# A change to a kernel

A Trainium2 kernel in raw Bass. Each change is traced through the code before it is run; then its result is given, and at the end why.

## The inputs

The reference program's inputs, by name, type and shape:

~~~text
L0_attn_inp: float32 [4, 2048, 512]
L0_attn_W_in: float32 [512, 2048]
L0_attn_conv_w: float32 [4, 1, 1024]
L0_attn_conv_b: float32 [1024]
L0_attn_W_x: float32 [1024, 32]
L0_attn_W_dt: float32 [1024, 1024]
L0_attn_b_dt: float32 [1024]
L0_attn_W_out: float32 [1024, 512]
L0_attn_A: float32 [1024, 16]
L0_attn_D: float32 [1024]
L0_ffn_W_r: float32 [512, 512]
L0_ffn_W_k: float32 [512, 512]
L0_ffn_W_v: float32 [512, 512]
L0_ffn_mu_r: float32 [512]
L0_ffn_mu_k: float32 [512]
~~~

## The kernel

This version passes the check below. Parts that the changes do not touch are left out, as marked.

~~~python
from contextlib import ExitStack
import concourse.bass as bass
from concourse import mybir
F32 = mybir.dt.float32
F32R = mybir.dt.float32r
ALU = mybir.AluOpType
ACT = mybir.ActivationFunctionType
P = 128
BATCH, SEQ, DM = 4, 2048, 512
DI, DS, KC = 1024, 16, 4
EPS = 1e-5
NB = DM // P
ND = DI // P
PAD_L, PAD_R = 1, 2
FT = 512
FJ = FT // P
FC = SEQ // FT
NX = FC
T = 256
TJ = T // P
TH = T + PAD_L + PAD_R
MC = SEQ // T
SG = 4
SD = 2
NG = DS // SG
NU = NG * ND
NC = 4
NX2 = 2
NH = 8
NM = 4
NL = 4
NA = 3
NP = 2
ROW = SEQ + PAD_L + PAD_R
def ffn_phase(nc, name, x_in, w_r, w_k, w_v, mu_r, mu_k, out, ahead, hT_pad=None):
# ... lines 36 to 38 left out
    with ExitStack() as ctx:
        def sb(n, shape, dt=F32):
            return ctx.enter_context(nc.sbuf_tensor(f"{name}_{n}", shape, dt))
        def sem(n):
            return ctx.enter_context(nc.semaphore(f"{name}_{n}"))
# ... lines 44 to 47 left out
        half = sb("half", [P, FJ])
# ... lines 49 to 76 left out
        ps_kr = [ctx.enter_context(nc.psum_tensor(f"{name}_ps_kr{n}", [P, 512], F32)) for n in range(2)]
        ps_v = [ctx.enter_context(nc.psum_tensor(f"{name}_ps_v{n}", [P, 512], F32)) for n in range(FJ)]
        ps_t = [ctx.enter_context(nc.psum_tensor(f"{name}_ps_t{n}", [P, 512], F32)) for n in range(2)]
# ... lines 80 to 126 left out
        W_ORDER = (1, 0, 2)
        def groups(nth, of=range(NB)):
            return [(NB * nth + o, W_ORDER[nth], o) for o in of]
        def over_chunks(eng, prologue, body):
            if prologue:
                prologue()
            for b in range(BATCH - 1):
                for c in range(FC):
                    body(b, c, FC * b + c, 0)
            for c in range(FC):
                body(BATCH - 1, c, FC * (BATCH - 1) + c, FC - c)
        def norms_before_2(i, left):
            return 2 * i + 3 - {1: 2, 2: 1}.get(left, 0)
        @block.sync
        def _(sp):
# ... lines 142 to 162 left out
            def body(b, c, i, left):
# ... lines 164 to 172 left out
                if not mixer and left == 1:
# ... lines 174 to 176 left out
                    return
                sp.wait_ge(*((s_xs, i + 1) if mixer else (s_x1, FJ * (i + 1))))
                sp.dma_start(out_v[i], x[c][:, :, :]).then_inc(s_out, 16)
                if left == 0:
# ... lines 181 to 191 left out
        def _(pool):
            nc.gpsimd.memset(ident[:, :], 0.0).then_inc(s_id, 1)
            nc.gpsimd.memset(half[:, :], -0.5).then_inc(s_id, 1)
            pool.wait_ge(s_id, 2)
            nc.gpsimd.affine_select(out=ident[:, :], in_=ident[:, :], compare_op=ALU.not_equal, fill=1.0,
# ... lines 197 to 200 left out
            def power(which, k):
                pool.wait_ge(s_ve, k + 1)
                nc.gpsimd.tensor_tensor(rstd[:, which], ve[:, which], half[:, :], ALU.pow).then_inc(s_rs, 1)
            def shift(i, slot):
                pool.wait_ge(s_tc, NB * (i + 1))
                pool.wait_ge(s_prev, i + 1)
                pool.wait_ge(s_xr, i)
                nc.gpsimd.tensor_tensor(dsh[:, :, :], xhT[:, slot, :, 1:FT + 1], xhT[:, slot, :, 0:FT],
                                        ALU.subtract).then_inc(s_dsh, 1)
            def first_shift():
                pool.wait_ge(s_prev, 1)
                for f in range(NB):
                    pool.wait_ge(s_tc, f + 1)
                    nc.gpsimd.tensor_tensor(dsh[:, f, :], xhT[:, 0, f, 1:FT + 1], xhT[:, 0, f, 0:FT],
                                            ALU.subtract).then_inc(s_dsh0, 1)
            def prologue():
                power(0, 0)
                first_shift()
                power(0, 1)
                shift(1, 1)
                power(0, 2)
            def body(b, c, i, left):
                if left == 0 or left > 2:
                    shift(i + 2, c % 2)
                if mixer:
                    power(1, norms_before_2(i, left))
                if left == 0 or left > 3:
                    power(0, norms_before_2(i, left) + 1 if mixer else i + 3)
            over_chunks(pool, prologue, body)
        @block.scalar
        def _(act):
            def copy_weights(nth, of=range(NB)):
                for g, n, o in groups(nth, of):
                    act.wait_ge(s_wt, g + 1)
                    nc.scalar.activation(w_hi[:, n, o, :], ps_t[o % 2][:, :], ACT.Copy).then_inc(s_wh, 1)
            def first_high_xk():
                for f in range(NB):
                    act.wait_ge(s_mk, f + 1)
                    nc.scalar.activation(xk_hi[:, f, :], mix[:, f, :], ACT.Copy).then_inc(s_hi0, 1)
            def copy_xhT(i, slot, seq_start):
                if not (isinstance(i, int) and i < 2):
                    act.wait_ge(s_xr, i - 1)
                if seq_start:
                    nc.scalar.activation(xhT[:, slot, :, 0], ident[:, 0:NB], ACT.Copy, scale=0.0).then_inc(s_prev, 1)
                else:
                    act.wait_ge(s_tc, NB * i)
                    nc.scalar.activation(xhT[:, slot, :, 0], xhT[:, 1 - slot, :, FT], ACT.Copy).then_inc(s_prev, 1)
                for f in range(NB):
                    act.wait_ge(s_t, NB * i + f + 1)
                    nc.scalar.activation(xhT[:, slot, f, 1:FT + 1], ps_t[f % 2][:, :], ACT.Copy).then_inc(s_tc, 1)
            def high_xk(i):
                if not (isinstance(i, int) and i == 0):
                    act.wait_ge(s_kr, 2 * NB * i - NB)
                act.wait_ge(s_mk, NB * (i + 1))
                nc.scalar.activation(xk_hi[:, :, :], mix[:, :, :], ACT.Copy).then_inc(s_hi, 1)
            def high_xr(i):
                if not (isinstance(i, int) and i == 0):
                    act.wait_ge(s_kr, 2 * NB * i)
                act.wait_ge(s_mr, NB * (i + 1))
                nc.scalar.activation(xr_hi[:, :, :], mix[:, :, :], ACT.Copy).then_inc(s_hi, 1)
            def copy_k(i, tiles=range(NB)):
                for d in tiles:
                    act.wait_ge(s_kr, 2 * NB * i + d + 1)
                    nc.scalar.activation(ka[:, d, :], ps_kr[d % 2][:, :], ACT.Relu).then_inc(s_kre, 1)
                    act.wait_ge(s_kre, 2 * NB * i + d + 1)
                    nc.scalar.activation(ka[:, d, :], ka[:, d, :], ACT.Square).then_inc(s_sq, 1)
                    act.wait_ge(s_sq, NB * i + d + 1)
                    nc.scalar.activation(ka_hi[:, d, :], ka[:, d, :], ACT.Copy).then_inc(s_relu, 1)
            def copy_r(i, tiles):
                if not (isinstance(i, int) and i == 0):
                    act.wait_ge(s_x1, FJ * i)
                for j in tiles:
                    act.wait_ge(s_kr, 2 * NB * i + NB + j + 1)
                    nc.scalar.activation(rt[:, j, :], ps_kr[j % 2][:, :], ACT.Tanh, scale=0.5).then_inc(s_kre, 1)
            def second_norm(i, c):
                act.wait_ge(s_nb, i + 1)
                for j in range(FJ):
                    nc.scalar.activation(h2[:, j, :], x[c][:, j, :], ACT.Identity, bias=shift2[:, j:j + 1],
                                         scale=rstd[:, 1, j:j + 1]).then_inc(s_h2, 1)
            def add_second_norm(i, c):
                for j in range(FJ):
                    ins = nc.scalar.activation(x[c][:, j, :], x[c][:, j, :], ACT.Identity, bias=shift2[:, j:j + 1],
                                               scale=gain2[:, j:j + 1])
                ins.then_inc(s_xs, 1)
            def copy_h2T(i, blocks):
                for f in blocks:
                    act.wait_ge(s_t2, NB * i + f + 1)
                    nc.scalar.activation(h2T[:, f, 0:FT], ps_t[f % 2][:, :], ACT.Copy).then_inc(s_t2c, 1)
            def prologue():
                act.wait_ge(s_id, 3)
                copy_weights(0)
                copy_xhT(0, 0, True)
                first_high_xk()
                copy_weights(1, range(2))
                copy_k(0, range(2))
                high_xr(0)
                copy_weights(1, range(2, NB))
                copy_k(0, range(2, NB))
                copy_weights(2)
                copy_xhT(1, 1, False)
                copy_r(0, range(2))
                high_xk(1)
                copy_r(0, range(2, FJ))
                high_xr(1)
# ... lines 305 to 328 left out
        def _(dve):
            V = nc.vector
            def moments(src, j):
                V.bn_stats(out=stats[:, j, :], in_=src[:, j, :]).then_inc(s_st, 1)
            def statistics(which, k):
                st = 2 * FJ * k
                dve.wait_ge(s_st, st + FJ)
                V.memset(mark[:, :], 0.0)
                for j in range(FJ):
                    V.bn_aggr(out=mv[:, which, j, :], in_=stats[:, j, :]).then_inc(s_st, 1)
                dve.wait_ge(s_st, st + 2 * FJ)
                V.tensor_scalar(ve[:, which], mv[:, which, :, 1], EPS, None, ALU.add).then_inc(s_ve, 1)
                dve.wait_ge(s_rs, k + 1)
            def norm(which, src, dst, k, done, before):
                for j in range(FJ):
                    moments(src, j)
                statistics(which, k)
                before()
                for j in range(FJ):
                    V.tensor_scalar(dst[:, j, :], src[:, j, :], mv[:, which, j, 0:1], rstd[:, which, j:j + 1],
                                    ALU.subtract, ALU.mult).then_inc(done, 1)
            def norm1(i, slot, k, nth):
                dve.wait_ge(s_x[slot], 16 * nth)
                def free():
                    if not (isinstance(i, int) and i == 0):
                        dve.wait_ge(s_t, NB * i)
                norm(0, x[slot], hx, k, s_hx, free)
# ... lines 356 to 369 left out
            def mixed_k(i, slot):
                mixed(i, slot, 1, xk_lo, xk_hi, s_mk, s_xk)
            def mixed_r(i, slot):
                mixed(i, slot, 0, xr_lo, xr_hi, s_mr, s_xr)
            def split_k(i):
                for d in range(NB):
                    dve.wait_ge(s_relu, NB * i + d + 1)
                    V.tensor_tensor(ka_lo[:, d, :], ka[:, d, :], ka_hi[:, d, :].bitcast(F32),
                                    ALU.subtract).then_inc(s_ka, 1)
            def centre(half):
                for c in range(2 * half, 2 * half + 2):
                    dve.wait_ge(s_mean, c + 1)
                    for f in range(NB):
                        w = ahead.w_in[:, f, 512 * c:512 * (c + 1)]
                        ins = V.tensor_tensor(w, w, ps_kr[c % 2][:, :], ALU.subtract)
                    ins.then_inc(s_cen, 1)
            def split_weights(nth, of=range(NB)):
                for g, n, o in groups(nth, of):
                    dve.wait_ge(s_wh, g + 1)
                    V.tensor_tensor(w_lo[:, n, o, :], ps_t[o % 2][:, :], w_hi[:, n, o, :].bitcast(F32),
                                    ALU.subtract).then_inc(s_wc, 1)
            def first_mixed_k():
                dve.wait_ge(s_mu, 2 * 16)
                for f in range(NB):
                    dve.wait_ge(s_dsh0, f + 1)
                    V.scalar_tensor_tensor(out=mix[:, f, :], in0=dsh[:, f, :], scalar=mu[:, 1, f:f + 1],
                                           in1=xhT[:, 0, f, 0:FT], op0=ALU.mult, op1=ALU.add).then_inc(s_mk, 1)
                for f in range(NB):
                    dve.wait_ge(s_hi0, f + 1)
                    ins = V.tensor_tensor(xk_lo[:, f, :], mix[:, f, :], xk_hi[:, f, :].bitcast(F32), ALU.subtract)
                ins.then_inc(s_xk, 1)
# ... lines 401 to 451 left out
        def _(pe):
            M = nc.tensor
            def turn_weights(nth, of=range(NB)):
                for g, n, c in groups(nth, of):
                    if c == 0:
                        pe.wait_ge(s_w[n], 16)
                    if c >= 2 or nth == 2:
                        pe.wait_ge(s_wc, g - 1)
                    elif nth == 1:
                        pe.wait_ge(s_tc, NB - 1 + c)
                    for o in range(NB):
                        ins = M.transpose(ps_t[c % 2][:, o * P:(o + 1) * P],
                                          w_nat[n][:, o, c * P:(c + 1) * P], ident[:, :])
                    ins.then_inc(s_wt, 1)
            def turn(i, src, ready, done, copied_before, blocks=range(NB)):
                pe.wait_ge(ready, FJ * (i + 1))
                for f in blocks:
                    copied_before(f)
                    for j in range(FJ):
                        ins = M.transpose(ps_t[f % 2][:, j * P:(j + 1) * P], src[:, j, f * P:(f + 1) * P], ident[:, :])
                    ins.then_inc(done, 1)
            def turn1(i):
                def bank(f):
                    if f >= 2:
                        pe.wait_ge(s_tc, NB * i + f - 1)
                    elif isinstance(i, int) and i < 2:
                        pe.wait_ge(s_wc, (2 * i + 1) * NB - 1 + f)
                    elif mixer and not (isinstance(i, int) and i < 3):
                        pe.wait_ge(s_t2c, NB * (i - 2))
                    else:
                        pe.wait_ge(s_tc, NB * i)
                turn(i, hx, s_hx, s_t, bank)
            def turn2(i, blocks=range(NB)):
                def bank(f):
                    if f >= 2:
                        pe.wait_ge(s_t2c, NB * i + f - 1)
                    elif isinstance(i, int) and i >= BATCH * FC - 2:
                        pe.wait_ge(s_tc, NB * BATCH * FC)
                        if i == BATCH * FC - 1:
                            pe.wait_ge(s_t2c, NB * i)
                    else:
                        pe.wait_ge(s_tc, NB * (i + 3))
                turn(i, h2, s_h2, s_t2, bank, blocks)
            def bank_free(n, first):
                if not (first and n < 2):
                    pe.wait_ge(s_kre, n - 1)
            def split_product(ps, terms):
                last = len(terms) - 1
                for n, (a_hi, a_lo, b_hi, b_lo) in enumerate(terms):
                    M.matmul(ps, a_hi, b_lo, start=(n == 0), stop=False)
                    M.matmul(ps, a_hi, b_hi, start=False, stop=False)
                    ins = M.matmul(ps, a_lo, b_hi, start=False, stop=(n == last))
                return ins
            def k_products(i, tiles=range(NB)):
                pe.wait_ge(s_xk, i + 1)
                for d in tiles:
                    bank_free(2 * NB * i + d, isinstance(i, int) and i == 0 and d < 2)
                    o = slice(d * P, (d + 1) * P)
                    ins = split_product(ps_kr[d % 2][:, :], [
                        (w_hi[:, 1, f, o], w_lo[:, 1, f, o], xk_hi[:, f, :], xk_lo[:, f, :]) for f in range(NB)])
                    ins.then_inc(s_kr, 1)
            def r_products(i, tiles=range(FJ)):
                pe.wait_ge(s_xr, i + 1)
                for j in tiles:
                    bank_free(2 * NB * i + NB + j, False)
                    t = slice(j * P, (j + 1) * P)
                    ins = split_product(ps_kr[j % 2][:, :], [
                        (xr_hi[:, f, t], xr_lo[:, f, t], w_hi[:, 0, f, :], w_lo[:, 0, f, :]) for f in range(NB)])
                    ins.then_inc(s_kr, 1)
            def v_products(i, c):
                pe.wait_ge(s_ka, NB * (i + 1))
                if c == 0:
                    pe.wait_ge(s_xk, i + 2)
                else:
                    pe.wait_ge(s_vt, FJ * i)
                for j in range(FJ):
                    t = slice(j * P, (j + 1) * P)
                    ins = split_product(ps_v[j][:, :], [
                        (ka_hi[:, d, t], ka_lo[:, d, t], w_hi[:, 2, d, :], w_lo[:, 2, d, :]) for d in range(NB)])
                    ins.then_inc(s_v, 1)
            def prologue():
                pe.wait_ge(s_id, 3)
                turn_weights(0)
                turn1(0)
                turn_weights(1, range(2))
                k_products(0, range(2))
                turn_weights(1, range(2, NB))
                k_products(0, range(2, NB))
                turn_weights(2)
                turn1(1)
                r_products(0)
            def w_in_means(half):
                for c in range(2 * half, 2 * half + 2):
                    if half:
                        pe.wait_ge(s_cen, c - 1)
                    for f in range(NB):
                        ins = M.matmul(ps_kr[c % 2][:, :], mean_w[:, :], ahead.w_in[:, f, 512 * c:512 * (c + 1)],
                                       start=(f == 0), stop=(f == NB - 1))
                    ins.then_inc(s_mean, 1)
            def body(b, c, i, left):
# ... lines 552 to 557 left out
                if mixer and left == 1:
                    w_in_means(1)
                if left == 0 or left > 2:
                    turn1(i + 2)
                if left == 0 or left > 1:
                    k_products(i + 1)
                    r_products(i + 1, range(2))
                if mixer:
                    turn2(i, range(2))
                if left == 0 or left > 1:
                    r_products(i + 1, range(2, FJ))
                if mixer:
                    turn2(i, range(2, NB))
            over_chunks(pe, prologue, body)
def bcast(ap, n):
    return ap.unsqueeze(1).to_broadcast([ap.shape[0], n, ap.shape[1]])
def mixer_phase(nc, hT_pad, xs_in, ahead, w_dt, w_out, w_k, mu_r, mu_k, bc_dram, out):
    xs_v = xs_in.rearrange("b (c j p) d -> (b c) p j d", c=MC, p=P)
    out_v = out.rearrange("b (c j p) d -> (b c) p j d", c=MC, p=P)
    LAST = BATCH * MC - 1
    with ExitStack() as ctx:
        def sb(n, shape):
            return ctx.enter_context(nc.sbuf_tensor(f"mx_{n}", shape, F32))
        def sem(n):
            return ctx.enter_context(nc.semaphore(f"mx_{n}"))
# ... lines 583 to 585 left out
        w_out_sb = sb("w_out", [P, ND, DM])
        cw, cb, bdt, d_sb, a_sb = ahead.cw, ahead.cb, ahead.bdt, ahead.d, ahead.a
        hst = sb("hst", [P, ND, DS])
        hT = [ahead.hT0, sb("hT1", [P, NB, TH])]
        u = sb("u", [P, 2, ND, T])
        en = sb("en", [P, 2, T])
        dl = sb("dl", [P, NL, T])
        du = sb("du", [P, 2, T])
        gy = sb("gy", [P, 2, ND, T])
        bs = sb("bs", [P, NG, SG, T])
        cs = sb("cs", [P, NG, SG, T])
        bc = sb("bc", [2 * DS, T])
        dbu = sb("dbu", [P, NM, SG, T])
        hc = sb("hc", [P, NC, SD, T])
        hx = sb("hx", [P, NX2, SD, T])
        hp = sb("hp", [P, NH, SG - SD, T])
        xo = sb("xo", [P, TJ, DM])
        yt = sb("yt", [P, 2, T])
        ps_y = [ctx.enter_context(nc.psum_tensor(f"mx_ps_y{n}", [P, 512], F32)) for n in range(2)]
        ps_c = ctx.enter_context(nc.psum_tensor("mx_ps_c", [P, 512], F32))
        ps_da = [ctx.enter_context(nc.psum_tensor(f"mx_ps_da{n}", [P, SD, T], F32)) for n in range(NA)]
        ps_m = [ctx.enter_context(nc.psum_tensor(f"mx_ps_m{n}", [P, 512], F32)) for n in range(NP)]
# ... lines 608 to 631 left out
        s_m1 = sem("dbu_ready")
        s_da = sem("da_ready")
        s_sc = sem("scanned")
        s_kd = sem("psum_state_kept")
# ... lines 636 to 655 left out
        IN_AT = [NG * b - NU - 9 for b in range(ND)]
        GATE_AT = [NG * b - 11 for b in range(ND)]
        BC_AT, CLEAR = [-10], -1
        DU_AT = [NG * b - 2 for b in range(ND)]
        SB = ND // 2
        DT_AT = [NG * b - 8 for b in range(ND)]
        U_SILU_AT = [SB * NG * k - NU + 5 for k in range(ND // SB)]
        Z_SILU_AT = [SB * NG * k + 5 for k in range(ND // SB)]
        YT_AT = [NG * b + NG + 5 for b in range(ND)]
        BACK_AT = [NG * b + NG + 5 for b in range(ND)]
        YG_AT = [NG * b + NG + 6 for b in range(ND)]
        OUT_AT = [NU - 6, NU - 2, NU + 2, NU + 10, NU + 13, NU + 14, NU + 15, NU + 18]
        OUT_PARTS = len(OUT_AT) // TJ
        LAST_OUT_AT = [24, 26]
        RES_AT = [NU - 7, NU + 12]
        EVAC_AT = [NU + 12, NU + 20]
        TAPS, ZCOPY, COPY = 1, 1, 2
        RELU, EXP, LOG, ADD = 2, 2, 3, 5
        KEEP_LAG, SUMC_LAG, SUM_LAG = 1, 3, 4
        TIMES = list(range(0, NU - NG, 2)) + list(range(NU - NG, NU))
        TIMES_AT = [n + 4 if n < NU - NG else n + 3 for n in TIMES]
        EARLIEST = IN_AT[0]
        DA_BANK = [p % NA for p in range(2 * NU - 1)] + [1]
        ALL_IN_PSUM = (4, 5, 20, 21)
        NE = len(ALL_IN_PSUM)
        def in_psum(p):
            return p % 2 == 0 or p % (2 * NU) // 2 in ALL_IN_PSUM
        def extra(n):
            return sum(m < n for m in ALL_IN_PSUM)
        def step_to(n):
            k = 1
            while n - k in ALL_IN_PSUM:
                k += 1
            return k
        def last_in_sbuf(n):
            while n % NU in ALL_IN_PSUM:
                n -= 1
            return n
        def is0(i):
            return isinstance(i, int) and i == 0
        def due(units, n, i, lag=0):
            shifts = [s for s in (2, 1, 0, -1) if not isinstance(i, int) or 0 <= i + s <= LAST]
            return [(b, s) for s in shifts for b, at in enumerate(units) if at + lag == n - NU * s]
        def due_before(units, n, lag=0):
            return [(b, c) for c in (1, 0) for b, at in enumerate(units) if at + lag + NU * c == n]
        def due_after(units, n, lag=0):
            return [b for b, at in enumerate(units) if at + lag == NU + n]
        def y_sum(b):
            return ps_y[b % 2][:, 0:T]
        def m_bank(b):
            return ps_m[b % 2]
        def in_bank(b):
            return ps_m[(b + 1) % 2]
        def over_chunks(eng, prologue, body, epilogue=None):
            if prologue:
                prologue()
            for c in range(MC):
                body(c, c % 2, c == 0)
            with eng.Fori(1, BATCH - 1) as b:
                for c in range(MC):
                    body(MC * b + c, c % 2, c == 0)
            for c in range(MC):
                body(MC * (BATCH - 1) + c, c % 2, c == 0)
            if epilogue:
                epilogue()
        @block.sync
        def _(sp):
            def load_hT(b, c, par):
                sp.dma_start(hT[par][:, :, :], hT_pad[:, :, bass.ds(ROW * b + T * c, TH)]).then_inc(s_ht[par], 16)
            def spread(g, dst, done, first):
                rows = bc_dram[first + SG * g:first + SG * (g + 1), :].rearrange("s t -> (s t)")
                sp.dma_start(dst[:, g].rearrange("p s t -> p (s t)"),
                             rows.unsqueeze(0).to_broadcast([P, SG * T])).then_inc(done[g], 16)
            def store_bc(i):
                sp.wait_ge(s_bc, 16 * (i + 1))
                sp.dma_start(bc_dram[:, :], bc[:, :]).then_inc(s_bcd, 16)
            def store_out(i):
                sp.wait_ge(s_o, TJ * (i + 1))
                sp.dma_start(out_v[i], xo[:, :, :]).then_inc(s_out, 16)
            def chunk(i, par, b_next, c_next):
# ... lines 736 to 747 left out
                for g in range(NG):
                    sp.wait_ge(s_m2, NU * i + NU - NG + g + 1)
                    sp.wait_ge(s_pr, NU * i + NU - NG + g + 1)
                    spread(g, cs, s_cl, DS)
            load_hT(0, 1, 1)
            sp.dma_start(w_dt_sb[:, :, :], w_dt.rearrange("(f p) n -> p f n", p=P)).then_inc(s_wdt, 16)
# ... lines 754 to 759 left out
            for g in range(NG):
                spread(g, bs, s_bl, 0)
                spread(g, cs, s_cl, DS)
                if g < 2:
                    sp.wait_ge(s_bl[g], 16)
            def last_pair(b):
                for par in range(2):
                    chunk(MC * b + MC - 2 + par, par, b + 1, par)
# ... lines 768 to 791 left out
        def _(pool):
            G = nc.gpsimd
# ... lines 794 to 797 left out
            def add_log(c, b):
                d = dl[:, b % NL, :]
                pool.wait_ge(s_sp, ND * c + (b + 1))
                G.tensor_tensor(d, d, en[:, b % 2, :], ALU.add).then_inc(s_dl, 1)
            def times_b(i, n, k):
                b, g = divmod(n, NG)
                if b == 0:
                    for m in range(k):
                        pool.wait_ge(s_bl[g + m], 16 * (i + 1))
                if g == 0:
                    pool.wait_ge(s_du, ND * i + b + 1)
                if not (is0(i) and n < NM):
                    pool.wait_ge(s_sc, 2 * NU * i + 2 * (n - NM + 2))
                G.tensor_tensor(dbu[:, n % NM:n % NM + k].rearrange("p n s t -> p (n s) t"),
                                bs[:, g:g + k].rearrange("p n s t -> p (n s) t"),
                                bcast(du[:, b % 2, :], k * SG), ALU.mult).then_inc(s_m1, k)
            def times_c(c, n):
                if not in_psum(2 * n + 1):
                    times_c_sbuf(c, n)
            def times_c_sbuf(c, n):
                b, g = divmod(n, NG)
                k = 1 if b == ND - 1 else 2
                if b == 0:
                    for m in range(k):
                        pool.wait_ge(s_cl[g + m], 16 * (c + 1))
                h = hp[:, n % NH:n % NH + k, :, :]
                pool.wait_ge(s_st, NU * c + (n + k))
                G.tensor_tensor(h, h, cs[:, g:g + k, SD:SG, :], ALU.mult).then_inc(s_pr, k - 1 + step_to(n))
            def delta_u(c, cp, b):
                pool.wait_ge(s_dl, ND * c + b + 1)
                G.tensor_tensor(du[:, b % 2, :], dl[:, b % NL, :], u[:, cp, b, :], ALU.mult).then_inc(s_du, 1)
            def prologue():
                for n in range(EARLIEST, 0):
                    for b, c in due_before(DT_AT, n, ADD):
                        add_log(c, b)
                    for b, c in due_before(DU_AT, n):
                        delta_u(c, c, b)
            def body(i, par, first):
                for n in range(NU):
                    if is0(i) and n < 2:
                        times_b(i, n, 1)
                    elif n % 2 == 0:
                        times_b(i, n, 2)
                    for bb, s in due(DU_AT, n, i):
                        delta_u(i + s, (par + s) % 2, bb)
                    for m, s in due(TIMES_AT, n, i):
                        times_c(i + s, TIMES[m])
                    for bb, s in due(DT_AT, n, i, ADD):
                        add_log(i + s, bb)
            def epilogue():
                for n in range(NU):
                    for m in due_after(TIMES_AT, n):
                        times_c(LAST, TIMES[m])
            over_chunks(pool, prologue, body, epilogue)
        @block.scalar
        def _(act):
            A = nc.scalar
            def first_tap(c, cp, b):
                act.wait_ge(s_pi, ND * c + (b + 1))
                if not (isinstance(c, int) and c < 2):
                    act.wait_ge(s_du, ND * (c - 2) + (b + 1))
                A.activation(u[:, cp, b, :], in_bank(b)[:, 0:T], ACT.Identity, bias=cb[:, b:b + 1],
                             scale=cw[:, 0, b:b + 1]).then_inc(s_c0, 1)
            def silu_u(c, cp, k):
                q = u[:, cp, SB * k:SB * (k + 1), :]
                act.wait_ge(s_cq, ND * c + SB * (k + 1))
                A.activation(q, q, ACT.Silu).then_inc(s_u, SB)
            def copy_y(c, b):
                act.wait_ge(s_r, NU * c + NG * (b + 1))
                A.activation(yt[:, b % 2, :], y_sum(b), ACT.Copy).then_inc(s_yt, 1)
            def skip(c, cp, b):
                act.wait_ge(s_u, ND * (c + 1))
                act.wait_ge(s_yt, ND * c + (b + 1))
                A.activation(y_sum(b), u[:, cp, b, :], ACT.Copy, scale=d_sb[:, b:b + 1]).then_inc(s_yd, 1)
            def copy_z(c, cp, b):
                act.wait_ge(s_pz, ND * c + (b + 1))
                if b == 0 and not (isinstance(c, int) and c < 2):
                    act.wait_ge(s_po, TJ * (c - 1))
                A.activation(gy[:, cp, b, :], m_bank(b)[:, 0:T], ACT.Copy).then_inc(s_zc, 1)
            def silu_z(c, cp, k):
                q = gy[:, cp, SB * k:SB * (k + 1), :]
                act.wait_ge(s_zc, ND * c + SB * (k + 1))
                A.activation(q, q, ACT.Silu).then_inc(s_zs, SB)
            def residual(c, j):
                act.wait_ge(s_x, 16 * (c + 1))
                if j == 0:
                    act.wait_ge(s_bc, 16 * (c + 2))
                else:
                    act.wait_ge(s_o, TJ * c + j)
                A.activation(ps_c[:, :], xo[:, j, :], ACT.Copy).then_inc(s_ri, 1)
            def copy_out(c, j):
                act.wait_ge(s_po, TJ * c + (j + 1))
                A.activation(xo[:, j, :], ps_c[:, :], ACT.Copy).then_inc(s_o, 1)
            def clear_bc(c):
                if not (isinstance(c, int) and c < 2):
                    act.wait_ge(s_o, TJ * (c - 1))
                A.activation(ps_c[0:2 * DS, 0:T], w_x_sb[0:2 * DS, :, :].rearrange("p k n -> p (k n)"), ACT.Copy,
                             scale=0.0).then_inc(s_bz, 1)
            def copy_bc(c):
                act.wait_ge(s_pb, c + 1)
                if not is0(c):
                    act.wait_ge(s_bcd, 16 * c)
                A.activation(bc[:, :], ps_c[0:2 * DS, 0:T], ACT.Copy).then_inc(s_bc, 16)
            def relu(c, b):
                act.wait_ge(s_pd, ND * c + (b + 1))
                if not (is0(c) and b < 2):
                    act.wait_ge(s_dl, ND * c + (b - 1))
                A.activation(en[:, b % 2, :], m_bank(b)[:, 0:T], ACT.Abs, bias=bdt[:, b:b + 1]).then_inc(s_abs, 1)
                A.activation(dl[:, b % NL, :], m_bank(b)[:, 0:T], ACT.Relu, bias=bdt[:, b:b + 1]).then_inc(s_rl, 1)
            def exp_neg(c, b):
                act.wait_ge(s_abs, ND * c + (b + 1))
                A.activation(en[:, b % 2, :], en[:, b % 2, :], ACT.Exp, scale=-1.0).then_inc(s_en, 1)
            def log(c, b):
                act.wait_ge(s_en, ND * c + (b + 1))
                A.activation(en[:, b % 2, :], en[:, b % 2, :], ACT.Ln, bias=1.0).then_inc(s_sp, 1)
            def keep(c, n):
                if in_psum(2 * n + 1):
                    return
                b, g = divmod(n, NG)
                act.wait_ge(s_sc, 2 * (NU * c + n + 1))
                A.activation(hst[:, b, SG * g + SD:SG * (g + 1)], hp[:, n % NH, :, T - 1], ACT.Copy).then_inc(s_st, step_to(n))
            def before(p):
                return max(q for q in range(p - 2 * NU, p) if DA_BANK[q % (2 * NU)] == DA_BANK[p])
            def bank_scanned(i, p):
                if not is0(i) or before(p) >= 0:
                    act.wait_ge(s_sc, 2 * NU * i + (before(p) + 1))
            def keep_psum(i, p):
                m = before(p)
                if is0(i) and m < 0:
                    return
                n = m // 2
                b, g = divmod(n % NU, NG)
                if m % 2 == 0:
                    act.wait_ge(s_m2, NU * i + (n + 1))
                    A.activation(hst[:, b, SG * g:SG * g + SD], ps_da[DA_BANK[p]][:, :, T - 1], ACT.Copy).then_inc(s_kd, 1)
                    act.wait_ge(s_kd, NU * i + (n + 1))
                else:
                    act.wait_ge(s_m2x, NE * i + extra(n) + 1)
                    A.activation(hst[:, b, SG * g + SD:SG * (g + 1)], ps_da[DA_BANK[p]][:, :, T - 1], ACT.Copy).then_inc(s_kdx, 1)
                    act.wait_ge(s_kdx, NE * i + extra(n) + 1)
            def prologue():
                act.wait_ge(s_wv, 16 * 6)
                A.preload_act_table_set("silu_and_others")
                for n in range(EARLIEST, 0):
                    for b, c in due_before(BC_AT, n + 1, COPY):
                        copy_bc(c)
                    for b, c in due_before(IN_AT, n, TAPS):
                        if not (b == 0 and c == 1):
                            first_tap(c, c, b)
                    if n == DT_AT[0] + RELU:
                        A.preload_act_table_set("natural_log_exp_and_others")
                    for b, c in due_before(DT_AT, n, RELU):
                        relu(c, b)
                        if b == 0:
                            exp_neg(c, b)
                            log(c, b)
                            first_tap(1, 1, 0)
                    for b, c in due_before(GATE_AT, n, ZCOPY):
                        copy_z(c, c, b)
                    for b, c in due_before(BC_AT, n, CLEAR):
                        clear_bc(c)
                    for b, c in due_before(DT_AT, n, EXP):
                        if b > 0:
                            exp_neg(c, b)
                    for b, c in due_before(DT_AT, n, LOG):
                        if b > 0:
                            log(c, b)
                    if due_before(Z_SILU_AT, n):
                        A.preload_act_table_set("silu_and_others")
                    for k, c in due_before(U_SILU_AT, n):
                        silu_u(c, c, k)
                    for k, c in due_before(Z_SILU_AT, n):
                        silu_z(c, c, k)
                    if due_before(Z_SILU_AT, n):
                        A.preload_act_table_set("natural_log_exp_and_others")
            def body(i, par, first):
                for n in range(NU):
                    b, g = divmod(n, NG)
                    if g == 0:
                        act.wait_ge(s_dl, ND * i + b + 1)
                    for half in range(2):
                        p = 2 * n + half
                        if in_psum(before(p)):
                            keep_psum(i, p)
                        else:
                            bank_scanned(i, p)
                        for k in range(SD):
                            s = SG * g + SD * half + k
                            ins = A.activation(ps_da[DA_BANK[p]][:, k, :], dl[:, b % NL, :], ACT.Exp, scale=a_sb[:, b, s:s + 1])
                        ins.then_inc(s_da, 1)
                        if half == 0:
                            for bb, s in due(DT_AT, n, i, RELU):
                                relu(i + s, bb)
                            for bb, s in due(IN_AT, n, i, TAPS):
                                first_tap(i + s, (par + s) % 2, bb)
                            for bb, s in due(YT_AT, n, i):
                                copy_y(i + s, bb)
                                skip(i + s, (par + s) % 2, bb)
                    if n >= KEEP_LAG:
                        keep(i, n - KEEP_LAG)
                    elif not is0(i):
                        keep(i - 1, NU + n - KEEP_LAG)
                    for bb, s in due(GATE_AT, n, i, ZCOPY):
                        copy_z(i + s, (par + s) % 2, bb)
                    for bb, s in due(BC_AT, n, i, CLEAR):
                        clear_bc(i + s)
                    for bb, s in due(BC_AT, n, i, COPY):
                        copy_bc(i + s)
                    for j, s in due(EVAC_AT, n, i):
                        copy_out(i + s, j)
                    for j, s in due(RES_AT, n, i):
                        if not (isinstance(i, int) and i + s == LAST):
                            residual(i + s, j)
                    for bb, s in due(DT_AT, n, i, EXP):
                        exp_neg(i + s, bb)
                    for bb, s in due(DT_AT, n, i, LOG):
                        log(i + s, bb)
                    if due(Z_SILU_AT, n, i):
                        A.preload_act_table_set("silu_and_others")
                        for k, s in due(Z_SILU_AT, n, i):
                            silu_z(i + s, (par + s) % 2, k)
                        for k, s in due(U_SILU_AT, n, i):
                            silu_u(i + s, (par + s) % 2, k)
                        A.preload_act_table_set("natural_log_exp_and_others")
            def epilogue():
                for n in range(NU):
                    if n < KEEP_LAG:
                        keep(LAST, NU + n - KEEP_LAG)
                    for b in due_after(YT_AT, n):
                        copy_y(LAST, b)
                        skip(LAST, LAST % 2, b)
            over_chunks(act, prologue, body, epilogue)
        @block.vector
        def _(dve):
            V = nc.vector
            def weights():
                dve.wait_ge(s_wv, 16 * 6)
            def conv(c, cp, b, step):
                q = u[:, cp, b, :]
                if step == 1:
                    dve.wait_ge(s_c0, ND * c + (b + 1))
                else:
                    dve.wait_ge(s_cv, (KC - 2) * ND * c + ((KC - 2) * b + step - 1))
                V.scalar_tensor_tensor(out=q, in0=in_bank(b)[:, step:step + T], scalar=cw[:, step, b:b + 1],
                                       in1=q, op0=ALU.mult, op1=ALU.add).then_inc(s_cq if step == KC - 1 else s_cv, 1)
            def gated(c, cp, b):
                q = gy[:, cp, b, :]
                dve.wait_ge(s_zs, ND * c + (b + 1))
                dve.wait_ge(s_yb, ND * c + (b + 1))
                V.tensor_tensor(q, y_sum(b), q, ALU.mult).then_inc(s_g, 1)
            def last_residual(j):
                dve.wait_ge(s_po, TJ * LAST + (j + 1))
                dve.wait_ge(s_x, 16 * (LAST + 1))
                V.tensor_tensor(xo[:, j, :], ps_m[j][:, :], xo[:, j, :], ALU.add).then_inc(s_o, 1)
            def scan(i, n, half, k, first):
                b, g = divmod(n, NG)
                p = 2 * n + half
                if k == 0:
                    dve.wait_ge(s_da, 2 * NU * i + (p + 1))
                s = SD * half + k
                da = ps_da[DA_BANK[p]][:, k, :]
                ins = V.tensor_tensor_scan(da if in_psum(p) else hp[:, n % NH, k, :], da, dbu[:, n % NM, s, :],
                                           0.0 if first else hst[:, b, SG * g + s:SG * g + s + 1], ALU.mult, ALU.add)
                if k == SD - 1:
                    ins.then_inc(s_sc, 1)
            def times_c(i, n):
                b, g = divmod(n, NG)
                dve.wait_ge(s_sc, 2 * NU * i + (2 * n + 1))
                if b == 0:
                    dve.wait_ge(s_cl[g], 16 * (i + 1))
                if not (is0(i) and n < NC):
                    dve.wait_ge(s_rc, NU * i + (n - NC + 1))
                V.tensor_tensor(hc[:, n % NC, :, :], ps_da[DA_BANK[2 * n]][:, :, :], cs[:, g, 0:SD, :],
                                ALU.mult).then_inc(s_m2, 1)
            def times_c_second(i, n):
                g, e = n % NG, extra(n)
                dve.wait_ge(s_sc, 2 * NU * i + (2 * n + 2))
                if not (is0(i) and e < NX2):
                    dve.wait_ge(s_rcx, NE * i + (e - NX2 + 1))
                V.tensor_tensor(hx[:, e % NX2, :, :], ps_da[DA_BANK[2 * n + 1]][:, :, :], cs[:, g, SD:SG, :],
                                ALU.mult).then_inc(s_m2x, 1)
            def prologue():
                weights()
                for n in range(EARLIEST, 0):
                    for b, c in due_before(IN_AT, n, TAPS):
                        for step in range(1, KC):
                            conv(c, c, b, step)
            def finish(i, par, n):
                for b, s in due(YG_AT, n, i):
                    gated(i + s, (par + s) % 2, b)
            def taps(i, par, n, step):
                for b, s in due(IN_AT, n, i, TAPS):
                    conv(i + s, (par + s) % 2, b, step)
            def body(i, par, first):
                for n in range(NU):
                    if not first:
                        dve.wait_ge(s_st, NU * i + last_in_sbuf(n - NU) + 1)
                        if n == 0:
                            dve.wait_ge(s_kd, NU * i - 2)
                        if n == NU - 2:
                            dve.wait_ge(s_kd, NU * i)
                        if n in ALL_IN_PSUM[:1]:
                            dve.wait_ge(s_kdx, NE * i)
                    dve.wait_ge(s_m1, NU * i + (n + 1))
                    if not (is0(i) and n < NH):
                        dve.wait_ge(s_r, NU * i + last_in_sbuf(n - NH) + 1)
                    scan(i, n, 0, 0, first)
                    if n - 1 in ALL_IN_PSUM:
                        times_c_second(i, n - 1)
                    scan(i, n, 0, 1, first)
                    scan(i, n, 1, 0, first)
                    taps(i, par, n, 1)
                    times_c(i, n)
                    taps(i, par, n, 2)
                    scan(i, n, 1, 1, first)
                    finish(i, par, n)
                    taps(i, par, n, 3)
            def epilogue():
                for n in range(NU):
                    for b in due_after(YG_AT, n):
                        gated(LAST, LAST % 2, b)
                for j in range(TJ):
                    last_residual(j)
            over_chunks(dve, prologue, body, epilogue)
        @block.tensor
        def _(pe):
            M = nc.tensor
            def input_product(c, cp, b):
                if is0(c):
                    if b >= 2:
                        pe.wait_ge(s_cq, b - 1)
                elif not (isinstance(c, int) and c == 1 and b == 0):
                    pe.wait_ge(s_rl, ND * (c - 1) + b)
                if b == 0:
                    pe.wait_ge(s_ht[cp], 8 * (c - cp) + 16)
                for f in range(NB):
                    ins = M.matmul(in_bank(b)[:, 0:TH], w_in_sb[:, f, b * P:(b + 1) * P], hT[cp][:, f, :],
                                   start=(f == 0), stop=(f == NB - 1))
                ins.then_inc(s_pi, 1)
            def gate_product(c, cp, b):
                if isinstance(c, int) and c == LAST and b > 0:
                    pe.wait_ge(s_rl, ND * c + b - 1)
                else:
                    pe.wait_ge(s_cq, ND * (c + 1) + b)
                for f in range(NB):
                    ins = M.matmul(m_bank(b)[:, 0:T], w_in_sb[:, f, DI + b * P:DI + (b + 1) * P], hT[cp][:, f, PAD_L:PAD_L + T],
                                   start=(f == 0), stop=(f == NB - 1))
                ins.then_inc(s_pz, 1)
            def bc_product(c, cp):
                pe.wait_ge(s_bz, c + 1)
                pe.wait_ge(s_u, ND * (c + 1))
                for k in range(ND):
                    ins = M.matmul(ps_c[0:2 * DS, 0:T], w_x_sb[:, k, :], u[:, cp, k, :],
                                   start=False, stop=(k == ND - 1), skip_group_check=True)
                ins.then_inc(s_pb, 1)
            def dt_product(c, cp, b):
                pe.wait_ge(s_zc, ND * c + (b + 1))
                pe.wait_ge(s_u, ND * (c + 1))
                for k in range(ND):
                    ins = M.matmul(m_bank(b)[:, 0:T], w_dt_sb[:, k, b * P:(b + 1) * P], u[:, cp, k, :],
                                   start=(k == 0), stop=(k == ND - 1))
                ins.then_inc(s_pd, 1)
            def out_product(c, cp, j, bs):
                if bs[0] == 0:
                    pe.wait_ge(s_ri, TJ * c + (j + 1))
                pe.wait_ge(s_g, ND * c + (bs[-1] + 1))
                for b in bs:
                    ins = M.matmul(ps_c[:, :], gy[:, cp, b, j * P:(j + 1) * P], w_out_sb[:, b, :],
                                   start=False, stop=(b == ND - 1), skip_group_check=True)
                if bs[-1] == ND - 1:
                    ins.then_inc(s_po, 1)
            def last_out_product(j, bs):
                if bs[0] == 0:
                    pe.wait_ge(s_rl, ND * (LAST + 1))
                pe.wait_ge(s_g, ND * LAST + (bs[-1] + 1))
                for b in bs:
                    ins = M.matmul(ps_m[j][:, :], gy[:, LAST % 2, b, j * P:(j + 1) * P], w_out_sb[:, b, :],
                                   start=(b == 0), stop=(b == ND - 1), skip_group_check=True)
                if bs[-1] == ND - 1:
                    ins.then_inc(s_po, 1)
            def turn_onto(b, pair, first):
                for k in range(SD):
                    for j in range(TJ):
                        ins = M.matmul(y_sum(b)[:, j * P:(j + 1) * P], pair[:, k, j * P:(j + 1) * P], ident[:, :],
                                       is_transpose=True, start=(first and k == 0 and j == 0), stop=False,
                                       skip_group_check=True)
                return ins
            def sum_psum_states(c, n):
                b, g = divmod(n, NG)
                if g == 0 and not (is0(c) and b < 2):
                    pe.wait_ge(s_g, ND * c + (b - 1))
                pe.wait_ge(s_m2, NU * c + (n + 1))
                turn_onto(b, hc[:, n % NC], g == 0).then_inc(s_rc, 1)
            def sum_states(c, n):
                b = n // NG
                if n in ALL_IN_PSUM:
                    e = extra(n)
                    pe.wait_ge(s_m2x, NE * c + e + 1)
                    turn_onto(b, hx[:, e % NX2], False).then_inc(s_rcx, 1)
                else:
                    pe.wait_ge(s_pr, NU * c + (n + 1))
                    turn_onto(b, hp[:, n % NH], False).then_inc(s_r, step_to(n))
            def turn_back(c, b):
                pe.wait_ge(s_yd, ND * c + (b + 1))
                for j in range(TJ):
                    ins = M.matmul(y_sum(b)[:, j * P:(j + 1) * P], yt[:, b % 2, j * P:(j + 1) * P], ident[:, :],
                                   is_transpose=True, start=False, stop=(j == TJ - 1), skip_group_check=True)
                ins.then_inc(s_yb, 1)
            def prologue():
                for n in range(EARLIEST, 0):
                    for b, c in due_before(DT_AT, n):
                        pe.wait_ge(s_wdt, 16)
                        dt_product(c, c, b)
                    for b, c in due_before(GATE_AT, n):
                        gate_product(c, c, b)
                    for b, c in due_before(IN_AT, n):
                        if not (b == 0 and c == 1):
                            input_product(c, c, b)
                    if n == DT_AT[0]:
                        input_product(1, 1, 0)
                    for b, c in due_before(BC_AT, n):
                        pe.wait_ge(s_wv, 16 * 6)
                        bc_product(c, c)
                pe.wait_ge(s_id, 2)
                pe.wait_ge(s_wo, 16)
            def body(i, par, first):
                for n in range(NU):
# ... lines 1225 to 1228 left out
                    for part, s in due(OUT_AT, n, i):
                        if isinstance(i, int) and i + s == LAST:
                            continue
                        j, k = divmod(part, OUT_PARTS)
                        out_product(i + s, (par + s) % 2, j, range(ND // OUT_PARTS * k, ND // OUT_PARTS * (k + 1)))
                    for b, s in due(BC_AT, n, i):
# ... lines 1235 to 1268 left out
class Ahead:
    def __init__(self, nc, ctx, w_in, conv_w, conv_b, w_x, b_dt, d_vec, a_mat):
        def sb(n, shape):
            return ctx.enter_context(nc.sbuf_tensor(f"mx_{n}", shape, F32))
        def sem(n):
            return ctx.enter_context(nc.semaphore(f"mx_{n}"))
# ... lines 1275 to 1300 left out
    def tokens(self, n):
        return self.w_in[:, n, :].rearrange("p (j d) -> p j d", j=FJ)
    def channels(self, n):
        return self.w_in[:, n, :].rearrange("p (f t) -> p f t", f=NB)
def program(nc, inp, w_in, conv_w, conv_b, w_x, w_dt, b_dt, w_out, a_mat, d_vec, w_r, w_k, w_v, mu_r, mu_k, out):
    xs = nc.dram_tensor("xs_scratch", (BATCH, SEQ, DM), F32).ap()
    x2 = nc.dram_tensor("x2_scratch", (BATCH, SEQ, DM), F32).ap()
    hT_pad = nc.dram_tensor("hT_scratch", (P, NB, BATCH * ROW), F32).ap()
    bc_dram = nc.dram_tensor("bc_scratch", (2 * DS, T), F32).ap()
    with ExitStack() as ctx:
        ahead = Ahead(nc, ctx, w_in, conv_w, conv_b, w_x, b_dt, d_vec, a_mat)
        ffn_phase(nc, "f1", inp, w_r, w_k, w_v, mu_r, mu_k, xs, ahead, hT_pad)
        mixer_phase(nc, hT_pad, xs, ahead, w_dt, w_out, w_k, mu_r, mu_k, bc_dram, x2)
        ffn_phase(nc, "f2", x2, w_r, w_k, w_v, mu_r, mu_k, out, ahead)
_INS = ["L0_attn_inp", "L0_attn_W_in", "L0_attn_conv_w", "L0_attn_conv_b", "L0_attn_W_x", "L0_attn_W_dt",
        "L0_attn_b_dt", "L0_attn_W_out", "L0_attn_A", "L0_attn_D", "L0_ffn_W_r", "L0_ffn_W_k", "L0_ffn_W_v",
        "L0_ffn_mu_r", "L0_ffn_mu_k"]
def kernel(**inputs):
# ... lines 1319 to 1323 left out
    for name in _INS:
        a = np.ascontiguousarray(inputs[name])
        arrays[f"in_{name}"] = a
        args.append(nc.dram_tensor(f"in_{name}", a.shape, mybir.dt.from_np(a.dtype), kind="ExternalInput").ap())
    args.append(nc.dram_tensor("out_dram", (BATCH, SEQ, DM), F32, kind="ExternalOutput").ap())
# ... lines 1329 to 1332 left out
~~~

## The check

Each version is built for the chip and then run in the instruction-level simulator with its race detector on. The run must end, and the outputs must be finite and agree with the reference within bounds. A version can fail by a data race, a semaphore race, a deadlock, NaN or inf, wrong values, a read of memory that it has not written, or a refusal by the build. The simulator fills memory that was never written with NaN and refuses most reads of bytes that still belong to an earlier tile.

## Change 1, to the kernel above

~~~diff
--- before.py
+++ after.py
@@ -676,8 +676,10 @@
         TIMES_AT = [n + 4 if n < NU - NG else n + 3 for n in TIMES]
         EARLIEST = IN_AT[0]
         DA_BANK = [p % NA for p in range(2 * NU - 1)] + [1]
-        ALL_IN_PSUM = (4, 5, 20, 21)
+        ALL_IN_PSUM = (10, 11, 26, 27)
         NE = len(ALL_IN_PSUM)
+        def before_visit(n):
+            return any(n % NU == (at + 1) % NU for at in Z_SILU_AT)
         def in_psum(p):
             return p % 2 == 0 or p % (2 * NU) // 2 in ALL_IN_PSUM
         def extra(n):
@@ -935,6 +937,17 @@
                     act.wait_ge(s_m2x, NE * i + extra(n) + 1)
                     A.activation(hst[:, b, SG * g + SD:SG * (g + 1)], ps_da[DA_BANK[p]][:, :, T - 1], ACT.Copy).then_inc(s_kdx, 1)
                     act.wait_ge(s_kdx, NE * i + extra(n) + 1)
+            def decay(i, p):
+                if in_psum(before(p)):
+                    keep_psum(i, p)
+                else:
+                    bank_scanned(i, p)
+                n, half = divmod(p, 2)
+                b, g = divmod(n, NG)
+                for k in range(SD):
+                    s = SG * g + SD * half + k
+                    ins = A.activation(ps_da[DA_BANK[p]][:, k, :], dl[:, b % NL, :], ACT.Exp, scale=a_sb[:, b, s:s + 1])
+                ins.then_inc(s_da, 1)
             def prologue():
                 act.wait_ge(s_wv, 16 * 6)
                 A.preload_act_table_set("silu_and_others")
@@ -976,16 +989,10 @@
                     if g == 0:
                         act.wait_ge(s_dl, ND * i + b + 1)
                     for half in range(2):
-                        p = 2 * n + half
-                        if in_psum(before(p)):
-                            keep_psum(i, p)
-                        else:
-                            bank_scanned(i, p)
-                        for k in range(SD):
-                            s = SG * g + SD * half + k
-                            ins = A.activation(ps_da[DA_BANK[p]][:, k, :], dl[:, b % NL, :], ACT.Exp, scale=a_sb[:, b, s:s + 1])
-                        ins.then_inc(s_da, 1)
-                        if half == 0:
+                        if before_visit(n) and half == 0:
+                            continue
+                        decay(i, 2 * n + half)
+                        if half == 0 or before_visit(n):
                             for bb, s in due(DT_AT, n, i, RELU):
                                 relu(i + s, bb)
                             for bb, s in due(IN_AT, n, i, TAPS):
@@ -997,6 +1004,8 @@
                         keep(i, n - KEEP_LAG)
                     elif not is0(i):
                         keep(i - 1, NU + n - KEEP_LAG)
+                    if before_visit(n + 1):
+                        decay(i, 2 * n + 2)
                     for bb, s in due(GATE_AT, n, i, ZCOPY):
                         copy_z(i + s, (par + s) % 2, bb)
                     for bb, s in due(BC_AT, n, i, CLEAR):
@@ -1105,9 +1114,12 @@
                     if n - 1 in ALL_IN_PSUM:
                         times_c_second(i, n - 1)
                     scan(i, n, 0, 1, first)
+                    if before_visit(n):
+                        times_c(i, n)
                     scan(i, n, 1, 0, first)
                     taps(i, par, n, 1)
-                    times_c(i, n)
+                    if not before_visit(n):
+                        times_c(i, n)
                     taps(i, par, n, 2)
                     scan(i, n, 1, 1, first)
                     finish(i, par, n)
~~~

### Trace

1. The hunks.
- Hunk 1: `ALL_IN_PSUM` goes from (4,5,20,21) to (10,11,26,27); `before_visit(n)` is new. Touches `in_psum`, `extra`, `step_to`, `last_in_sbuf`, and through them `s_st`, `s_pr`, `s_r`, `s_m2x`, `s_kdx`, `s_rcx`, `hx`, `hp`, `hst`.
- Hunk 2: the decay code becomes `decay(i, p)`: `ps_da`, `dl`, `s_da`, `s_kd`.
- Hunk 3: on ScalarE, half 0 is skipped when `before_visit(n)`; relu, first_tap, copy_y and skip then follow half 1.
- Hunk 4: `decay(i, 2n+2)` is issued one unit early, after `keep`.
- Hunk 5: on VectorE, `times_c` moves ahead of `scan(i,n,1,0)` when `before_visit(n)`.

2. Constants. NG=4, ND=8, NU=32, SB=4. `Z_SILU_AT`=[5,21], so `before_visit` holds at n=6 and 22; the hoisted decays are p=12 (at n=5) and p=44 (at n=21). n+1=32 gives 0, false. `DA_BANK[p]`=p%3, except p=63, bank 1. The decays are still issued in ascending p, so the `s_da` and `s_kd` counts keep their meaning. No new tiles or operand kinds appear.

3. Hoisted decay(12): does it lose the `s_dl` wait? That wait sits at g==0. n=6 is b=1, g=2, and `act.wait_ge(s_dl, ND*i+2)` was passed at n=4. n=22 is b=5, waited at n=20. `before(12)`=9, odd, n=4, no longer in PSUM, so `bank_scanned` waits `s_sc>=64i+10`, raised by scan(4,1,1), whose ScalarE inputs (`s_da` 10) precede. `before(44)`=41, n=20, likewise. Neither can block.

4. decay(13) at n=6: `before(13)`=10, `keep_psum` waits `s_m2>=32i+6` (times_c(5)), and then `s_kd>=32i+6`. VectorE's unit 5 needs taps only if `IN_AT`+1 falls there. `IN_AT`=4b−41; with s=1, 4b−40+32=n gives n=4b−8, multiples of 4 only. RELU: 4b−6, so n=6 has relu(b=3) and n=22 has relu(b=7). `YT_AT`=4b+9 is odd. Only relu slides later, from after p=12 to after p=13, still before `exp_neg` of the same unit, which waits `s_abs`.

5. Moved `times_c(6)`: it reads `ps_da[0]` (p=12), written in place by scan(6,0,0) and scan(6,0,1). Is this same-engine read ordered? `dve.wait_ge(s_sc, 2*NU*i + (2*n+1))`=64i+13 is met only by scan(6,0,1)'s increment, which settles it. It also waits `s_rc>=32i+3`, TensorE's sum_psum_states(2), which needs `s_m2` 3 only. The TensorE body is partly left out.

6. The `s_st` count under the new tuple. `keep(n)` adds `step_to(n)`; n=10, 11 add nothing; keep(12) adds 3: 10 to 13. keep(28): 26 to 29. The chunk total is 32. VectorE waits `NU*i + last_in_sbuf(n-NU) + 1`: at n=10, −22%32=10 steps to −23, value 32(i−1)+10, reached exactly by keep(9). At n=12 the value is 32(i−1)+13, exact. No wait falls inside a jump.

7. GpSimd `times_c`: `TIMES`=0,2,…,26,28,…,31. n=10 and n=26 are skipped, both members of each pair being in PSUM. times_c_sbuf(12): k=2, waits `s_st>=14` (keep(13)), adds 1+3=4: 10 to 14. times_c_sbuf(28): b=7, k=1, waits `s_st>=29` (keep(28), exact), adds 0+`step_to(28)`=3: 26 to 29. Then 30, 31, 32. TensorE's `sum_states(12)` waits `s_pr>=13`, met by the jump 10 to 14; the pair increment already made odd values fall in jumps, and a single increment meets it. `sum_states(28)` waits 29, exact. The sync waits on `s_pr`, 29..32, are exact.

8. Reuse of `cs`. The sync engine overwrites `cs[:, g]` after `s_m2>=32i+29+g` and `s_pr>=32i+29+g`. New readers: times_c_second(26) reads `cs[:,2,SD:]` in VectorE unit 27, times_c_second(27) reads `cs[:,3,SD:]` in unit 28. Spread g=2 waits `s_m2` 31, times_c(30), issued later on VectorE; g=3 waits times_c(31). The Trainium skill (PSUM page) gives VectorE a strict FIFO queue, which alone is issue order; beyond that, ScalarE waits `s_m2x` in keep_psum for p=56 (before=53) and p=58 (before=55), and times_c(30) follows scans that waited `s_da` 61. That chain orders it by semaphores. GpSimd reads by times_c_sbuf(24) of g=0,1 precede `s_pr` 29. First read of new `cs`: times_c_second(10) has no `s_cl` wait, but times_c(2) waited `s_cl[2]` at b=0 on the same engine.

9. `keep_psum` for odd m. m=21 (n=10) is kept at p=24, m=23 at p=26, m=53 at 56, m=55 at 58. `extra` gives 0,1,2,3; waits `s_m2x>=4i+1..4`. times_c_second(10) is issued in unit 11 after scan(11,0,0), which needs `s_da` 23; p=24 comes later, so no cycle. Bank check: scan(11,0,0) is on bank 22%3=1, times_c_second(10) reads bank 0, ScalarE may write p=23 on bank 2. All differ. For p=58 at unit 29, times_c_second(27) in unit 28 needs `s_da` 57, already raised. The wrap: before(61)=58, before(63)=61, before(0)=−4, before(1)=−1, before(2)=−2; unit 31 and 30 odd halves stay in SBUF, unaffected.

10. `hst` for PSUM second halves. `if n in ALL_IN_PSUM[:1]` now waits at n=10 for `s_kdx>=4i`, all four copies of chunk i−1, before scan(10,1,·) reads `hst`. The write in chunk i follows `s_m2x`, which follows `s_sc>=2n+2`. Covered both ways. The last copy falls at p=58, inside the chunk.

11. `hp` ring, NH=8, wait `s_r>=32i+last_in_sbuf(n-8)+1`. n=12 writes slot 4, waits 5 (unit 4 read). n=18 writes slot 2, last used by unit 2; waits `s_r` 10. n=19 also 10. n=20 waits 13, reached by sum_states(12) adding 3. Across chunks: n=2 gives −6, 26 mod 32, steps to −7, value 32(i−1)+26; slot 2 was last used by unit 18, read at `s_r` 19. n=3 the same; n=4 waits 29, exact. Each slot's last reader is covered.

12. `copy_y(c,b)` waits `s_r>=32c+4(b+1)`. With the new tuple, b=2 needs 12: `s_r` goes 10 to 13 at sum_states(12). b=6 needs 28: 26 to 29 at sum_states(28). Formerly 8 and 24 were exact. Does this guard `y_sum(2)`? sum_states(12) is issued after sum_states(11), and the Trainium skill (PSUM page) states matmuls start and complete in program order, so the data is complete. One increment alone meets the wait, so it is not ambiguous, as with `s_pr` 13.

13. Can the later increment deadlock? copy_y(2) is at ScalarE unit 17 after p=34. sum_states(12) needs `s_pr` 14, times_c_sbuf(12) at GpSimd unit 16, which needs keep(13) at ScalarE unit 14 and times_b(16), needing `s_sc` 28. All precede. With `SUM_LAG`=4 it sits at TensorE unit 16, before turn_back(2) at 17; its placement is in left-out lines. Unit 12 is b=3, `ps_y[1]`, while copy_y(2) reads `ps_y[0]`; sum_psum_states(16) onto `ps_y[0]` waits `s_g` for b=2. copy_y(6) is at 33; sum_states(28) needs GpSimd unit 31, keep(28) at unit 29. No cycle appears.

14. `hx` slots: e=2 waits `s_rcx>=4i+1`, e=0 waits 4i−1, sum_states(26) of the previous chunk; both long done.

15. Weighing. No printed line gives a certain fault. The riskiest places are `copy_y`'s waits at 12 and 28, now met by a three-step jump, closed by `.then_inc(s_r, step_to(n))` with matmul order, and the `cs` overwrite, closed through `s_m2x`. A semaphore complaint there or a cycle in left-out TensorE lines is possible but not shown. The forecast is a pass.

Verdict before the run: it passes the check (chance of passing: 77 in 100).

### Result

The version passed the check. It also gave the right result on a Trainium2 chip.

## Why change 1 passed

A near version failed with a data race:

~~~text
PsumBankConflict: PSUM bank conflict (core 0): DVE READ(mx_ps_da0) and the earlier Activation WRITE(mx_ps_da0) both use PSUM bank 3, partitions 0-31, and nothing orders them: the earlier instruction is Activation instruction #598 and engine DVE is only synchronized with Activation instructions through #597.
Prior Instruction I-10351 : ACT Activation out=[dt.float32@mx_ps_da0_set+256:[[512, 128], [1, 256]]] in=[dt.float32@mx_dl_set:[[1024, 128], [1, 256]], 0, dt.float32@mx_a_set+1:[[128, 128], [1, 1]], 0] func=ActivationFunctionType.Exp  update:S[mx_da_ready]++1
[cut]
~~~

From that version to this one:

~~~diff
--- before.py
+++ after.py
@@ -947,6 +947,6 @@
                 for k in range(SD):
                     s = SG * g + SD * half + k
-                    A.activation(ps_da[DA_BANK[p]][:, k, :], dl[:, b % NL, :], ACT.Exp,
-                                 scale=a_sb[:, b, s:s + 1]).then_inc(s_da, 1)
+                    ins = A.activation(ps_da[DA_BANK[p]][:, k, :], dl[:, b % NL, :], ACT.Exp, scale=a_sb[:, b, s:s + 1])
+                ins.then_inc(s_da, 1)
             def prologue():
                 act.wait_ge(s_wv, 16 * 6)
@@ -1062,5 +1062,6 @@
                 b, g = divmod(n, NG)
                 p = 2 * n + half
-                dve.wait_ge(s_da, DS * ND * i + (SD * p + k + 1))
+                if k == 0:
+                    dve.wait_ge(s_da, 2 * NU * i + (p + 1))
                 s = SD * half + k
                 da = ps_da[DA_BANK[p]][:, k, :]
~~~

The weakest place is `decay`, into which this change moves the `ps_da` writes. Each `ps_da` tile is `[P, SD, T]` fp32, 2 × 256 × 4 = 2048 bytes, so both `k` slices share one PSUM bank. The Trainium skill page "PSUM — Partial Sum Buffer" states the rule: two engines on one bank and quadrant collide even at different columns. The message applies the same rule.

The move keeps `ins.then_inc(s_da, 1)` after the `k` loop. `scan` waits `dve.wait_ge(s_da, 2 * NU * i + (p + 1))` at `k == 0`, so VectorE enters a bank only after its last write. The same pair protected the original kernel. The hoisted `decay(i, 2 * n + 2)` (p = 12, 44) keeps p ascending, so the count still names the right bank.

The near version incremented per activation and waited `SD * p + k + 1`. I-10351 writes `mx_ps_da0_set+256` with scale `mx_a_set+1`, which is the `k = 1` slice of p = 0. The VectorE read is not named; it is likely the `k = 0` scan, released by the preceding activation (#597) while #598 could still write bank 3. That version on a chip: not run.

The trace in hindsight. Steps 2 to 4 (ascending p, `s_dl` already waited, `before(12)` = 9) and steps 6, 7, 11 and 12 (recounted `step_to` jumps) carried the forecast. The trace never tested where `decay` increments `s_da`; step 2 only says the counts keep their meaning, so the bank-wide risk that the near run shows went unnamed. Steps 5 and 13 rested on left-out TensorE lines; unit 16 for `sum_states(12)` was inferred from `SUM_LAG`. The result settles both doubts of step 15: the waits at 12 and 28 inside a jump drew no semaphore report, and no cycle arose.

To carry over. When writes into a PSUM tile are moved or re-signalled, compute the tile's bytes per partition; if its slices share a bank, check that the other engine's first access waits on the last write to that bank, not on the write of its own slice.
